# A change to a kernel

A Trainium2 kernel in raw Bass. Each change is traced through the code before it is run; then its result is given, and at the end why.

## The inputs

From the reference program:

~~~python
kernel_name = 'mk_seq_preln_d1_jaxref_r8_dae108'
_drawn_inputs = setup_inputs
def setup_inputs(seed: int=0):
    np.random.seed(seed)
    _w = jnp.asarray
    def _L0_attn_setup():
        import jax, jax.numpy as jnp
        import numpy as np
        HIDDEN = 512
        HEADS = 32
        D_K = HIDDEN // HEADS
        key = jax.random.key(seed)
        ks = jax.random.split(key, 5)
        scale = 1.0 / np.sqrt(HIDDEN)
        x = jax.random.normal(ks[0], (2, 256, HIDDEN), dtype=jnp.float32)
        w_q = jax.random.uniform(ks[1], (HIDDEN, HIDDEN), jnp.float32, -scale, scale)
        w_k = jax.random.uniform(ks[2], (HIDDEN, HIDDEN), jnp.float32, -scale, scale)
        w_v = jax.random.uniform(ks[3], (HIDDEN, HIDDEN), jnp.float32, -scale, scale)
        w_o = jax.random.uniform(ks[4], (HIDDEN, HIDDEN), jnp.float32, -scale, scale)
        return {'x': x, 'w_q': w_q, 'w_k': w_k, 'w_v': w_v, 'w_o': w_o}
    _L0_attn_in = _L0_attn_setup()
    def _L0_ffn_setup():
        import jax, jax.numpy as jnp
        import numpy as np
        H, F, E, K = (512, 800, 8, 2)
        B, S = (1, 64)
        key = jax.random.key(seed)
        k0, k1, k2, k3, k4 = jax.random.split(key, 5)
        x = jax.random.normal(k0, (B, S, H), dtype=jnp.float32)
        gate_w = jax.random.normal(k1, (E, H), dtype=jnp.float32) * 0.02
        w1 = jax.random.normal(k2, (E, F, H), dtype=jnp.float32) * 0.02
        w3 = jax.random.normal(k3, (E, F, H), dtype=jnp.float32) * 0.02
        w2 = jax.random.normal(k4, (E, H, F), dtype=jnp.float32) * 0.02
        return {'x': x, 'gate_w': gate_w, 'w1': w1, 'w2': w2, 'w3': w3}
    _L0_ffn_in = _L0_ffn_setup()
    _d = {'L0_attn_x': _L0_attn_in['x'], 'L0_attn_w_q': _L0_attn_in['w_q'], 'L0_attn_w_k': _L0_attn_in['w_k'], 'L0_attn_w_v': _L0_attn_in['w_v'], 'L0_attn_w_o': _L0_attn_in['w_o'], 'L0_ffn_gate_w': _L0_ffn_in['gate_w'], 'L0_ffn_w1': _L0_ffn_in['w1'], 'L0_ffn_w2': _L0_ffn_in['w2'], 'L0_ffn_w3': _L0_ffn_in['w3']}
    _x0 = _d['L0_attn_x']
    _d['L0_attn_x'] = jax.random.normal(jax.random.fold_in(jax.random.key(seed), 1), (2, 512, 512), dtype=_x0.dtype)
    del _x0
    return _d
def setup_inputs(seed=0):
    import zlib
    import numpy as np
    out = dict(_drawn_inputs(seed))
    spreads = {}
    factors = {'L0_attn_w_q': 5.831,
     'L0_attn_w_k': 4.907,
     'L0_attn_w_v': 3.023,
     'L0_attn_w_o': 3.0,
     'L0_ffn_gate_w': 3.956,
     'L0_ffn_w1': 3.502,
     'L0_ffn_w2': 3.421,
     'L0_ffn_w3': 3.413}
    for name, (base, spread) in spreads.items():
        noise = np.random.default_rng([zlib.crc32(name.encode()), seed]).standard_normal(out[name].shape)
        drawn = base * np.exp(spread * noise) if base else spread * noise
        out[name] = jnp.asarray(drawn.astype(out[name].dtype))
    for name, factor in factors.items():
        out[name] = (out[name] * factor).astype(out[name].dtype)
    return out
~~~

## The kernel

This version passes the check below. Parts that the changes do not touch are left out, as marked.

~~~python
import concourse.bass as bass
from concourse import mybir
from contextlib import ExitStack
P = 128
B, S, HID = 2, 512, 512
NH, D = 32, 16
T = B * S
NT = T // P
TPB = S // P
HC = HID // P
E, F, TOPK = 8, 800, 2
FC = -(-F // P)
# ... lines 13 to 15 left out
NG = B * NH // GH
# ... lines 17 to 35 left out
UNIT = 2 * HC * P
TUNIT = 2 * HC * FTAIL
NU = FC
LOADS = ((0, 2), (2, 4), (4, NU))
W13 = (FC - 1) * UNIT + TUNIT
PARTS = 3
EPS = 1e-5
def moe_layer(nc: bass.Bass, x, wq, wk, wv, wo, gw, w13, w2, w2t, out):
    f32, f32r, bf16 = mybir.dt.float32, mybir.dt.float32r, mybir.dt.bfloat16
    fp16 = mybir.dt.float16
    i32, u32 = mybir.dt.int32, mybir.dt.uint32
    ALU, ACT, AX = mybir.AluOpType, mybir.ActivationFunctionType, mybir.AxisListType
    xn2_dram = nc.dram_tensor("xn2_rows", [1 + T, HID], f32, kind="Internal").ap()
    ctx = ExitStack()
    with ctx:
        def sem(name):
            return ctx.enter_context(nc.semaphore(name))
        def sb(c, name, shape, dt=f32):
            return c.enter_context(nc.sbuf_tensor(name, shape, dt))
        ident = sb(ctx, "ident", [P, P])
        idle_b = sb(ctx, "idle_b", [P, 2 * P], bf16)
        ones_b = sb(ctx, "ones_b", [P, P], bf16)
        before_b = sb(ctx, "before_b", [P, P], bf16)
# ... lines 59 to 64 stand in the diff
        e_before = sb(ctx, "e_before", [P, E, E])
        tile_of = sb(ctx, "tile_of", [P, E, E])
        sub_of = sb(ctx, "sub_of", [P, NSUB])
        full_at = sb(ctx, "full_at", [P, E, SUBS])
        key_bias = sb(ctx, "key_bias", [P, E])
        cap_bias = sb(ctx, "cap_bias", [P, E])
        row_of = sb(ctx, "row_of", [P, P])
        tokens_0 = sb(ctx, "tokens_0", [P, NT])
        from_row_0 = sb(ctx, "from_row_0", [P, 2], u32)
        token_parts = sb(ctx, "token_parts", [P, 2, TOPK, NT])
        dump_1 = sb(ctx, "dump_1", [P, NSUB])
        gw_pad = sb(ctx, "gw_pad", [P, HC, 32])
        chunk_sum = sb(ctx, "chunk_sum", [P, E])
        proj = ExitStack()
        q_hi = sb(proj, "q_hi", [P, NT, S], f32r)
        q_lo = sb(proj, "q_lo", [P, NT, S], f32r)
        k_hi = sb(proj, "k_hi", [P, NT, S], f32r)
        k_lo = sb(proj, "k_lo", [P, NT, S], f32r)
        o_all = q_hi[:, :, :].bitcast(f32)
        wo_sb = q_lo[:, 0:HC, :].bitcast(f32)
        w_raw = [t[:, HC:2 * HC, :].bitcast(f32) for t in (q_lo, k_lo, k_hi)]
        att = ExitStack()
        q_shape, k_shape = [P, 4, S], [P, 4, S]
# ... lines 88 to 117 left out
        wo_hi = sb(tail, "wo_hi", [P, HC, HID], f32r)
# ... lines 119 to 122 left out
        w13_hi = sb(ctx, "w13_hi", [P, (FC - 1) * UNIT], f32r)
        w13_lo = sb(ctx, "w13_lo", [P, (FC - 1) * UNIT], f32r)
# ... lines 125 to 128 left out
        x1 = sb(ctx, "x1", [P, NT, HID])
        xn2 = sb(ctx, "xn2", [P, NT, HID])
        w13_sb = sb(ctx, "w13_sb", [P, W13])
        w2_sb = sb(ctx, "w2_sb", [P, FC, HID])
        w2_lo = sb(ctx, "w2_lo", [P, FC - 1, HID], f32r)
        xg, y_sb = xn2[:, 0:SUBS, :], xn2[:, SUBS:2 * SUBS, :]
        yT = x1[:, :, :].rearrange("p t h -> p (t h)")[:, 0:HC * CAP].rearrange("p (h t) -> p h t", h=HC)
# ... lines 136 to 203 left out
        s_x = [sem(f"s_x{b}") for b in range(B)]
# ... lines 205 to 217 left out
        s_var, s_std = sem("s_var"), sem("s_std")
# ... lines 219 to 226 left out
        s_mx = sem("s_mx")
        s_mt = sem("s_mt")
        s_mr = sem("s_mr")
        s_st = sem("s_st")
        s_ex = sem("s_ex")
        s_pv = sem("s_pv")
        s_or = sem("s_or")
        s_so = [sem(f"s_so{r}") for r in range(2)]
        s_rc = sem("s_rc")
        s_rb = sem("s_rb")
        s_sh = sem("s_sh")
        s_on = sem("s_on")
        s_oc = [sem(f"s_oc{r}") for r in range(2)]
        s_zero, s_zt = sem("s_zero"), sem("s_zt")
        s_tail = sem("s_tail")
        s_init = sem("s_init")
        s_rows = sem("s_rows")
        s_rank_0, s_hot_0, s_inv_0 = (sem(n) for n in ("s_rank_0", "s_hot_0", "s_inv_0"))
        s_sorted, s_xt_0, s_xh_0, s_xl_0 = (sem(n) for n in ("s_sorted", "s_xt_0", "s_xh_0", "s_xl_0"))
        s_hot, s_inv, s_where = sem("s_hot"), sem("s_inv"), sem("s_where")
        s_heavy, s_invw, s_weight = sem("s_heavy"), sem("s_invw"), sem("s_weight")
        s_op, s_res, s_xn2, s_t2, s_t2e, s_lg = (sem(n) for n in ("s_op", "s_res", "s_xn2", "s_t2", "s_t2e", "s_lg"))
        s_lsh, s_lex, s_pick, s_rank, s_slot = (sem(n) for n in ("s_lsh", "s_lex", "s_pick", "s_rank", "s_slot"))
# ... lines 250 to 255 stand in the diff
        s_xt, s_xh, s_xl = (sem(n) for n in ("s_xt", "s_xh", "s_xl"))
        s_ug, s_up, s_silu, s_act = (sem(n) for n in ("s_ug", "s_up", "s_silu", "s_act"))
        s_ah, s_al = (sem(n) for n in ("s_ah", "s_al"))
        s_tail_lo, s_tail_sum = sem("s_tail_lo"), sem("s_tail_sum")
        s_down, s_yt, s_yr, s_ye = (sem(n) for n in ("s_down", "s_yt", "s_yr", "s_ye"))
        s_last = sem("s_last")
        s_add = [sem(f"s_add{m}") for m in range(SUBS)]
        s_now, s_sent = sem("s_now"), sem("s_sent")
        N_CONST = 18
        jobs = []
        for b in range(B):
            if b == 0:
                jobs += [("t", b, i) for i in range(TPB)]
            jobs += [(kind, b, i) for kind in "qk" for i in range(HC)]
            if b == 0:
                jobs += [("v", 0, 0), ("v", 0, 1), ("t", 1, 0), ("v", 0, 2), ("t", 1, 1), ("v", 0, 3),
                         ("t", 1, 2), ("t", 1, 3)]
            else:
                jobs += [("v", b, i) for i in range(TPB)]
        n_of = {j: n for n, j in enumerate(jobs)}
        a_count = [n + 1 for n in range(len(jobs))]
        d_count, c = [], 0
        for j in jobs:
            c += j[0] in "tqk"
            d_count.append(c)
        nj = len(jobs) // B
# ... lines 282 to 346 left out
        def unit_at(u):
            return u * UNIT, UNIT if u < NU - 1 else TUNIT
# ... lines 349 to 364 left out
        def _(sp):
# ... lines 366 to 394 left out
            for s in range(-4, NG + 2):
# ... lines 396 to 441 left out
                if s in (NG - 2, NG - 1):
                    b = s - (NG - 2)
                    sp.wait_ge(s_st, UNITS * (NG - 2))
                    sp.dma_start(x1[:, b * TPB:(b + 1) * TPB, :], x_t[:, b * TPB:(b + 1) * TPB, :]).then_inc(s_x[b], 16)
# ... lines 446 to 449 left out
                        sp.value_load(new_i[0:1, bass.ds(i, 1)], min_val=0, max_val=1))
            def load13(q, e, cond):
                u0, u1 = LOADS[q]
                at = slice(unit_at(u0)[0], sum(unit_at(u1 - 1)))
                sp.dma_start(w13_sb[:, at], w13[bass.ds(e, 1), :, at].rearrange("a p n -> (a p) n"),
                             cond=cond).then_inc(s_w13[q], 16)
            def load2(e, cond):
                sp.dma_start(w2_sb[:, 0:FC - 1, :].rearrange("p c f -> p (c f)"),
                             w2[bass.ds(e, 1), :, :].rearrange("a p n -> (a p) n"), cond=cond).then_inc(s_w2, 16)
                sp.dma_start(w2_sb[0:STACK, FC - 1, :],
                             w2t[bass.ds(e, 1), :, :].broadcast_to([3, FTAIL, HID]), cond=cond).then_inc(s_w2, 16)
            def ahead(i):
                e, new = of_tile(i)
                for q, (_, u1) in enumerate(LOADS):
                    sp.wait_ge(s_lo13, NU * (i - 1) + u1)
                    load13(q, e, new)
                if isinstance(i, int) and i == 1:
                    for m in range(subs_of(1)):
                        sp.wait_ge(s_xg[m], 16 * (landed(1, m) + 1))
                    sp.dma_start(out[0:T, :].rearrange("(n p) h -> p n h", p=P), x1[:, :, :]).then_inc(s_init, 16)
                for h in range(3):
                    sp.wait_ge(s_lo2[h], i)
                load2(e, new)
# ... lines 473 to 479 stand in the diff
                sp.wait_ge(s_xg[m], 16)
            sp.wait_ge(s_tail, 1)
            load2(0, None)
            sp.wait_ge(s_slot, 1)
            for i in range(1, E):
                ahead(i)
            n = tiles_taken(sp)
            with sp.Fori(E, MT) as i:
                with sp.If(i < n):
                    ahead(i)
        @block.gpsimd
        def _(pool):
            pool.memset(idle_b[:, :], 1.0).then_inc(s_idle, 1)
            pool.memset(ident[:, :], 0.0).then_inc(s_zero, 1)
            pool.memset(before_b[:, :], 1.0).then_inc(s_zero, 1)
            pool.memset(rec_row[:, :], 0.0).then_inc(s_zero, 1)
            pool.wait_ge(s_zero, 3)
            pool.affine_select(out=ident[:, :], in_=ident[:, :], compare_op=ALU.not_equal, fill=1.0,
                               base=0, pattern=[[-1, P]], channel_multiplier=1).then_inc(s_const, 1)
            pool.affine_select(out=before_b[:, :], in_=before_b[:, :], compare_op=ALU.is_gt, fill=0.0,
                               base=0, pattern=[[1, P]], channel_multiplier=-1).then_inc(s_const, 1)
            pool.memset(ones_b[:, :], 1.0).then_inc(s_const, 1)
            pool.wait_ge(s_xn, TPB)
# ... lines 503 to 535 left out
            prepare(1)
            pool.wait_ge(s_job, n_of["k", 1, HC - 1] + 1)
            prepare(2)
            pool.wait_ge(s_job, len(jobs))
            prepare(3)
            for g in range(NG):
                pool.wait_ge(s_sh, g + 1)
                if g >= 2:
                    pool.wait_ge(s_oc[g % 2], 16 * (g // 2))
                pool.tensor_tensor(o_norm[:, g % 2, :], o_raw[:, g % 2, :], rec_all[:, :],
                                   ALU.mult).then_inc(s_on, 1)
                if g == 10:
                    pool.wait_ge(s_wo, 16)
                    for c in range(HC):
                        pool.tensor_copy(wo_hi[:, c, :], wo_sb[:, c, :]).then_inc(s_woh, 1)
                    for c in range(HC):
                        pool.wait_ge(s_woh, c + 1)
                        pool.tensor_tensor(wo_lo[:, c, :], wo_sb[:, c, :], wo_hi[:, c, :].bitcast(f32),
                                           ALU.subtract).then_inc(s_wol, 1)
                if g % 2 == 1 and g < NG - 1:
                    c = g // 2
                    for done in s_oc:
                        pool.wait_ge(done, 16 * (c + 1))
                    pool.tensor_copy(o_hi[:, c, :], o_all[:, c, :]).then_inc(s_oh, 1)
# ... lines 560 to 565 stand in the diff
                for m in range(subs_of(i)):
                    rows = rows_of_sub(i, m)
                    pool.indirect_dma_start(
                        out=xg[0:rows, m, :], out_offset=None, in_=xn2_dram[:, :],
                        in_offset=bass.IndirectOffsetOnAxis(ap=at[0:rows, m:m + 1], axis=0)).then_inc(s_xg[m], 16)
            def rows_in(i, count):
                n = subs_of(i)
                pool.tensor_copy(from_now[:, 0:n], from_row[:, bass.ds(sub_at(i), n)]).then_inc(s_now, 1)
                pool.wait_ge(s_now, count)
                pool.tensor_tensor(carrier[:, SUBS:], dump_1[:, 0:1], dump_1[:, 0:1], ALU.add)
                gather(from_now, i)
            def add_rows(i, count):
                n = subs_of(i)
                pool.tensor_copy(to_now[:, 0:n], to_row[:, bass.ds(sub_at(i), n)]).then_inc(s_now, 1)
                pool.wait_ge(s_now, count)
                for m in range(n):
                    rows = rows_of_sub(i, m)
                    pool.wait_ge(s_ye, subs_ahead(i) + m + 1)
                    pool.tensor_tensor(carrier[:, m:m + 1], dump_1[:, 0:1], dump_1[:, 0:1], ALU.add)
                    pool.indirect_dma_start(
                        out=out[:, :], out_offset=bass.IndirectOffsetOnAxis(ap=to_now[0:rows, m:m + 1], axis=0),
                        in_=y_sb[0:rows, m, :], in_offset=None, compute_op=ALU.add).then_inc(s_add[m], 16)
            def added(i):
                for m in range(SUBS):
# ... lines 590 to 593 left out
            pool.wait_ge(s_rows, 16 * (1 + B))
# ... lines 595 to 616 left out
        def _(pe):
# ... lines 618 to 721 left out
            def project(o, t, c0, c1):
# ... lines 723 to 732 left out
                if c1 == HC:
                    last.then_inc(s_op, 1)
# ... lines 735 to 738 left out
            for a, b in steps:
                ga, pa = (NG, 0) if a is None else (2 + a // TPB, a % TPB)
                s, p = divmod(b, TPB)
                group, kc = (s - 1, p + 2) if p < 2 else (s, p - 2)
                done = group_done(a, b)
                if ga < NG and pa == 0 and ga % 2 == 0:
                    pe.wait_ge(s_stack[(ga // 2) % RING], 16 * 12 * (ga // 2 // RING + 1))
                if p == 0 and s < NG:
                    pe.wait_ge(s_row[s % 4], 32 * (s // 4 + 1))
                no_pv = 2 - p if s == 0 and p < 2 else 0
                key_max(ga, 4 * pa)
                keep_warm(ps_o, no_pv)
                key_max(ga, 4 * pa + 1)
                keep_warm(ps_o, no_pv)
                pv(group, kc)
                if done is not None:
                    max_t(done)
                key_max(ga, 4 * pa + 2)
                scores(s, 2 * p)
                keep_warm(ps_o, no_pv)
                key_max(ga, 4 * pa + 3)
                scores(s, 2 * p + 1)
                keep_warm(ps_o, no_pv)
# ... lines 762 to 768 stand in the diff
                    last = pe.transpose(o[:, c * P:(c + 1) * P], xn2[:, t, c * P:(c + 1) * P], ident[:, :])
                last.then_inc(s_t2, 1)
            def chunk_logits(n, t0, t1):
                pe.wait_ge(s_gw, 16)
                pe.wait_ge(s_t2e, t1)
                pe.wait_ge(s_res, TPB + n + 1)
                o = ps4[:, n, 0:(t1 - t0) * P].rearrange("p (t n) -> p t n", t=t1 - t0)
                for c in range(HC):
                    last = pe.matmul(o[32 * c:32 * c + 32, :, :], gw_pad[:, c, :], xn2T[:, t0:t1, c, :],
                                     start=True, stop=True, tile_position=(0, 32 * c))
                last.then_inc(s_part, 1)
            def summed(n, t0, t1):
                pe.wait_ge(s_sum, 1)
                pe.wait_ge(s_or, NG)
                if n == 1:
                    pe.wait_ge(s_res, TPB + 3)
                pe.wait_ge(s_partc, n + 1)
                for t in range(t0, t1):
                    last = pe.matmul(lg_banks[n][:, t * E:(t + 1) * E], lg_t[:, n, (t - t0) * P:(t - t0 + 1) * P],
                                     chunk_sum[:, :], start=True, stop=True)
                last.then_inc(s_lg, 1)
            def logits(t):
                pe.wait_ge(s_t2e, t + 1)
                pe.wait_ge(s_res, NT)
# ... lines 793 to 801 left out
            for t in range(3):
                turned(t)
# ... lines 804 to 807 left out
            turned(3)
            turned(4)
            pe.wait_ge(s_or, NG)
            keep_warm(ps_o, 4)
            turned(5)
            chunk_logits(0, 0, TPB)
            keep_warm(ps_o, 4)
            turned(6)
            summed(0, 0, TPB)
            chunk_logits(1, TPB, NT - 1)
            turned(7)
# ... lines 819 to 865 left out
            def up(i):
# ... lines 867 to 874 left out
                for u in range(NU):
# ... lines 876 to 881 left out
                    pe.wait_ge(s_lo13, NU * i + u + 1)
# ... lines 883 to 887 left out
                    if u < NU - 1:
                        for half, done in ((0, s_ug), (1, s_up)):
                            if u >= 2:
                                pe.wait_ge((s_silu, s_act)[half], NU * i + u - 1)
                            for c in range(HC):
# ... lines 893 to 895 left out
                                last = three(ps4[:, pair + half, 0:cap], w13_hi[:, w], w13_lo[:, w], xgT_hi[:, c, 0:cap],
# ... lines 897 to 991 left out
        def _(a):
            def root(n, t0, t1):
                a.wait_ge(s_var, n)
                a.activation(rstd[:, t0:t1], rstd[:, t0:t1], ACT.Sqrt).then_inc(s_std, 1)
# ... lines 996 to 1004 left out
            root(1, 0, 2)
            a.wait_ge(s_wq0, 16)
            a.activation(w_hi[0][:, :, 0:P], w_raw[0][:, :, 0:P], ACT.Copy).then_inc(s_wqh, 1)
            for n, (kind, b, i) in enumerate(jobs):
                o = job_bank[n]
                if (kind, b, i) == ("q", 0, 0):
# ... lines 1011 to 1013 left out
                    root(3, TPB, NT)
                elif n == 0:
                    root(2, 2, TPB)
# ... lines 1017 to 1026 left out
                if n >= nj and (1, 2) in between[n - nj]:
                    maxima(0)
            for at, b in steps:
                s, p = divmod(b, TPB)
                if p == 1 and s >= 1:
                    g = s - 1
                    a.wait_ge(s_pv, TPB * (g + 1))
                    if g >= 2:
                        a.wait_ge(s_so[g % 2], 16 * (g // 2))
                        a.wait_ge(s_on, g - 1)
                    a.activation(o_raw[:, g % 2, :], ps_o[:, :], ACT.Copy).then_inc(s_or, 1)
                if group_done(at, b) is not None:
                    maxima(group_done(at, b))
                for u in (2 * p, 2 * p + 1):
                    if s < NG:
                        n = s * UNITS + u
                        kc, half = divmod(u, 2)
                        m = s * TPB + kc
                        if m >= 2 and half == 0:
                            a.wait_ge(s_pv, m - 1)
                        a.wait_ge(s_st, n + 1)
                        a.activation(probs_t[:, kc % 2, 2 * half:2 * half + 2, :], ps4[:, 2 * (n % 2):2 * (n % 2) + 2, :],
                                     ACT.Exp, scale=D ** -0.5).then_inc(s_ex, 1)
            def turned(t):
# ... lines 1051 to 1056 stand in the diff
            def split13(i, u):
                first = isinstance(i, int) and i == 0
                a.wait_ge(s_w13[min(u // 2, len(LOADS) - 1)], 16 * (i + 1))
                if not first:
                    a.wait_ge(s_up, NU * (i - 1) + u + 1)
                at = slice(unit_at(u)[0], sum(unit_at(u)))
                if u < NU - 1:
                    a.activation(w13_hi[:, at], w13_sb[:, at], ACT.Copy).then_inc(s_hi13, 1)
                else:
                    a.activation(tail_w[:, :, 0, :], w13_sb[:, at].rearrange("p (c n) -> p c n", c=HC),
                                 ACT.Copy).then_inc(s_hi13, 1)
            root(B + 2, 0, 2)
            root(B + 3, 2, 3)
            root(B + 4, 3, 4)
            for done in s_oc:
                a.wait_ge(done, 16 * NG // 2)
            a.activation(o_hi[:, NG // 2 - 1, :], o_all[:, NG // 2 - 1, :], ACT.Copy).then_inc(s_endh, 1)
# ... lines 1074 to 1087 stand in the diff
            def split2(i, h):
                a.wait_ge(s_w2, 32 * (i + 1))
                downs_done(a, i)
                c = slice(FC // 2, FC) if h else slice(0, FC // 2)
                a.activation(w2_hi[:, c, :], w2_sb[:, c, :], ACT.Copy).then_inc(s_hi2, 1)
            def silu(i, u, cap):
                first = isinstance(i, int) and i == 0
                tail = u == NU - 1
                if tail:
                    a.wait_ge(s_up, NU * (i + 1))
                else:
                    a.wait_ge(s_ug, (NU - 1) * i + u + 1)
                if u >= 2:
                    a.wait_ge(s_act, NU * i + u - 1)
                elif not first:
                    a.wait_ge(s_act, NU * i)
                if tail:
                    a.activation(tail_lo[:, 0:cap], ps4[2 * FTAIL:P, 2 * (u % 2), 0:cap], ACT.Copy).then_inc(s_tail_lo, 1)
                    a.wait_ge(s_tail_sum, i + 1)
                    a.activation(gate[FTAIL:2 * FTAIL, u % 2, 0:cap], tail_sum[0:FTAIL, 0:cap],
                                 ACT.Silu).then_inc(s_silu, 1)
                else:
                    a.activation(gate[:, u % 2, 0:cap], ps4[:, 2 * (u % 2), 0:cap], ACT.Silu).then_inc(s_silu, 1)
# ... lines 1111 to 1135 left out
            def y_out(i, m):
# ... lines 1137 to 1145 left out
                a.activation(y_sb[0:rows, m, :], y_bank(i, m)[0:rows, :], ACT.Copy,
                             scale=inv[0:rows, 1, bass.ds(sub_at(i) + m, 1)]).then_inc(s_ye, 1)
            def step(i):
                cap = cap_of(i)
                follows = isinstance(i, int) and i < LAST
                for u in range(NU):
# ... lines 1152 to 1159 left out
                    if follows and u == 4:
                        split13(i + 1, 0)
                        split13(i + 1, 1)
# ... lines 1163 to 1165 left out
                if follows:
                    for h in range(HC):
                        if h < subs_of(i + 1):
                            rows_hi(i + 1, h)
                        for u in ((2,), (3, 4), (5,), (6,))[h]:
                            split13(i + 1, u)
# ... lines 1172 to 1176 left out
            for u in range(1, NU):
                split13(0, u)
# ... lines 1179 to 1188 left out
            with a.Fori(E, MT) as i:
                with a.If(i < n):
                    for m in range(2):
                        rows_hi(i, m)
                    for u in range(NU):
                        split13(i, u)
                    step(i)
        @block.vector
        def _(v):
            chain, norms = [0], [0]
            def link(ins):
                chain[0] += 1
                ins.then_inc(s_dve, 1)
                v.wait_ge(s_dve, chain[0])
            def spread(x, t0, t1):
                for t in range(t0, t1):
                    ins = v.bn_stats(stats[:, t, :], x[:, t, :])
                link(ins)
            def variance(t0, t1):
                for t in range(t0, t1):
                    ins = v.bn_aggr(aggr[:, t, :], stats[:, t, :])
                link(ins)
                v.tensor_scalar(rstd[:, t0:t1], aggr[:, t0:t1, 1], EPS, None, ALU.add).then_inc(s_var, 1)
            def scaled(to, x, t0, t1, done):
                norms[0] += 1
                v.wait_ge(s_std, norms[0])
                link(v.reciprocal(rstd[:, t0:t1], rstd[:, t0:t1]))
# ... lines 1216 to 1221 stand in the diff
                v.tensor_tensor(w_lo[which][:, :, at], w_raw[which][:, :, at], w_hi[which][:, :, at].bitcast(f32),
                                ALU.subtract).then_inc(s_wl, 1)
            def maximum(g, u2):
                _, _, col = scores_at(u2)
                v.wait_ge(s_sn, g * 16 + u2 + 1)
                v.tensor_reduce(neg_max[:, g % 2, col:col + 1], max_bank(g, u2), AX.X, ALU.max,
                                negate=True).then_inc(s_mx, 1)
            v.wait_ge(s_x[0], 16)
            spread(x_sb, 0, 2)
            variance(0, 2)
            v.wait_ge(s_x_more, 16)
            spread(x_sb, 2, TPB)
            scaled(x_sb, x_sb, 0, 2, s_xn)
            variance(2, TPB)
            v.wait_ge(s_wqh, 1)
            v.tensor_tensor(w_lo[0][:, :, 0:P], w_raw[0][:, :, 0:P], w_hi[0][:, :, 0:P].bitcast(f32),
                            ALU.subtract).then_inc(s_wql, 1)
            scaled(x_sb, x_sb, 2, TPB, s_xn)
            for n, (kind, b, i) in enumerate(jobs):
                if (kind, b, i) == ("q", 0, 0):
                    weights(0)
                    weights(1)
                    weights(2)
# ... lines 1245 to 1247 left out
                    scaled(x_sb, x_sb, TPB, NT, s_xn)
                if kind == "t":
                    v.wait_ge(s_ja, a_count[n])
                    at = slice(i * P, (i + 1) * P)
                    v.tensor_tensor(xnT_lo[:, :, at], job_bank[n].rearrange("p (c t) -> p c t", c=HC),
                                    xnT_hi[:, :, at].bitcast(f32), ALU.subtract).then_inc(s_jd, 1)
                elif kind in "qk":
                    hi, lo = (q_hi, q_lo) if kind == "q" else (k_hi, k_lo)
                    v.wait_ge(s_ja, a_count[n])
                    v.tensor_tensor(lo[:, b * HC + i, :], job_bank[n], hi[:, b * HC + i, :].bitcast(f32),
                                    ALU.subtract).then_inc(s_jd, 1)
# ... lines 1259 to 1261 left out
            def residual(t):
                v.wait_ge(s_x[t // TPB], 32)
                v.wait_ge(s_op, t + 1)
                o = max_bank(t, "projection") if t < TPB else ps4[:, t % TPB, :]
                v.tensor_tensor(x1[:, t, :], o, x1[:, t, :], ALU.add).then_inc(s_res, 1)
            def spread_x1(t0, t1):
                v.wait_ge(s_res, t1)
                spread(x1, t0, t1)
                variance(t0, t1)
            for s in range(0, NG + 2):
# ... lines 1272 to 1274 left out
                for u2 in range(16):
# ... lines 1276 to 1278 left out
                    if u2 == 1 and g >= 0:
                        v.wait_ge(s_so[g % 2], 16 * (g // 2 + 1))
                        v.reciprocal(sum_rec[:, g % 2, :], sum_rec[:, g % 2, :]).then_inc(s_rc, 1)
                        if s == NG - 1:
                            residual(0)
                            v.tensor_reduce(chunk_sum[:, :], ident[:, :].rearrange("p (c k) -> p c k", c=HC)[:, :, 0:E]
                                            .rearrange("p c e -> p e c"), AX.X, ALU.max).then_inc(s_sum, 1)
                        elif s == NG:
                            residual(1)
                            spread_x1(0, 2)
                        elif s == NG + 1:
                            scaled(xn2, x1, 0, 2, s_xn2)
                            residual(2)
                    if u2 == 11 and g >= 0:
                        v.wait_ge(s_rb, 16 * (g + 1))
                        if g >= 1:
                            v.wait_ge(s_on, g)
                        v.stream_shuffle(rec_all[:, :], rec_row[:, :], [1] * 32).then_inc(s_sh, 1)
            spread_x1(2, 3)
            residual(3)
            scaled(xn2, x1, 2, 3, s_xn2)
            spread_x1(3, 4)
            v.wait_ge(s_endh, 1)
            v.tensor_tensor(o_lo[:, NG // 2 - 1, :], o_all[:, NG // 2 - 1, :], o_hi[:, NG // 2 - 1, :].bitcast(f32),
                            ALU.subtract).then_inc(s_endl, 1)
            scaled(xn2, x1, 3, 4, s_xn2)
# ... lines 1305 to 1311 stand in the diff
            wide = lambda a: a.unsqueeze(2).broadcast_to([P, NT, E])
            def split13(i, u):
                v.wait_ge(s_hi13, NU * i + u + 1)
                if not (isinstance(i, int) and i == 0):
                    v.wait_ge(s_up, NU * (i - 1) + u + 1)
                at = slice(unit_at(u)[0], sum(unit_at(u)))
                if u < NU - 1:
                    v.tensor_tensor(w13_lo[:, at], w13_sb[:, at], w13_hi[:, at].bitcast(f32),
                                    ALU.subtract).then_inc(s_lo13, 1)
                else:
# ... lines 1322 to 1329 stand in the diff
                    ins = v.max(top[:, t, :], lg[:, t, :])
                link(ins)
                for t in tiles:
                    ins = v.max_index(top_i[:, t, :], top[:, t, :], lg[:, t, :])
            link(ins)
            link(v.tensor_copy(top_f[:, :, :], top_i[:, :, :]))
            for k in range(TOPK):
                ins = v.tensor_tensor(pick[:, k, :, :], e_of[:, :, :], wide(top_f[:, :, k]), ALU.is_equal)
            link(ins)
            v.tensor_tensor(picks[:, :, :], pick[:, 0, :, :], pick[:, 1, :, :], ALU.add).then_inc(s_pick, 1)
            v.tensor_tensor(gap[:, :], top[:, :, 1], top[:, :, 0], ALU.subtract).then_inc(s_lsh, 1)
            link(v.tensor_tensor(tokens[:, :, :], token_parts[:, 0, :, :], token_parts[:, 1, :, :], ALU.add))
            v.tensor_tensor(tokens_0[:, :], tokens[:, 0, :], picks[:, :, 0], ALU.mult)
            rank_0 = ps_m[:, 0:NT * E].rearrange("p (t e) -> p t e", e=E)[:, :, 0]
            v.wait_ge(s_rank_0, 1)
            link(v.tensor_scalar(sub_0[:, :], rank_0, float(P), None, ALU.is_ge))
            v.tensor_tensor(token_of_0[:, :, 1], tokens_0[:, :], sub_0[:, :], ALU.mult)
            link(v.scalar_tensor_tensor(row_0[:, :], sub_0[:, :], -float(P), rank_0, ALU.mult, ALU.add))
            v.tensor_tensor(token_of_0[:, :, 0], tokens_0[:, :], token_of_0[:, :, 1], ALU.subtract)
            v.tensor_tensor(row_hot_0[:, :, :], row_of[:, :].unsqueeze(1).broadcast_to([P, NT, P]),
                            row_0[:, :].unsqueeze(2).broadcast_to([P, NT, P]), ALU.is_equal).then_inc(s_hot_0, 1)
            v.wait_ge(s_rank, 1)
            count_e = ps2[:, 0, 0:E]
            per_expert = lambda a: a.unsqueeze(1).broadcast_to([P, NT, E])
            link(v.scalar_tensor_tensor(key[:, :], count_e, float(E), key_bias[:, :], ALU.mult, ALU.add))
# ... lines 1355 to 1359 left out
            link(v.scalar_tensor_tensor(cap_e[:, :], place[:, :], -float(STEP), cap_bias[:, :], ALU.mult, ALU.add))
            link(v.tensor_tensor(over[:, :], count_e, cap_e[:, :], ALU.subtract))
            v.tensor_tensor(beyond[:, 0, :, :], ps_m[:, 0:NT * E].rearrange("p (t e) -> p t e", e=E),
                            per_expert(cap_e[:, :]), ALU.subtract).then_inc(s_sorted, 1)
# ... lines 1364 to 1366 left out
            link(v.tensor_tensor(c_bef[:, :, :], e_before[:, :, :],
                                 c_f[:, :].unsqueeze(1).broadcast_to([P, E, E]), ALU.mult))
            link(v.tensor_reduce(first[:, :], c_bef[:, :, :], AX.X, ALU.add))
            link(v.tensor_tensor(ends[:, :], first[:, :], c_f[:, :], ALU.add))
            v.tensor_scalar(over_at[:, :], first[:, :], float(CAP_MORE), float(P * MORE_AT), ALU.mult, ALU.add)
            link(v.scalar_tensor_tensor(base_e[:, :], place[:, :], float(SUBS * P), cap_e[:, :], ALU.mult, ALU.add))
            v.tensor_tensor(slot_e[:, :, :], beyond[:, 0, :, :], per_expert(base_e[:, :]), ALU.add)
            link(v.tensor_tensor(jump[:, :], over_at[:, :], base_e[:, :], ALU.subtract))
            link(v.scalar_tensor_tensor(beyond[:, 1, :, :], beyond[:, 0, :, :], 0.0, per_expert(jump[:, :]),
                                        ALU.is_ge, ALU.mult))
            link(v.tensor_tensor(slot_e[:, :, :], slot_e[:, :, :], beyond[:, 1, :, :], ALU.add))
            for k in range(TOPK):
                ins = v.tensor_tensor(slot_p[:, k, :, :], pick[:, k, :, :], slot_e[:, :, :], ALU.mult)
# ... lines 1380 to 1384 left out
            v.scalar_tensor_tensor(slot_row[:, :, :], slot_sub[:, :, :], -float(P), slot_f[:, :, :], ALU.mult, ALU.add)
            def experts_of_tiles():
# ... lines 1387 to 1390 left out
                link(v.tensor_tensor(owner[:, 1, :, :], owner[:, 0, :, :], e_of[:, :, :], ALU.mult))
# ... lines 1392 to 1395 left out
                link(v.tensor_tensor(new_f[:, 1:MT], tile_f[:, 1:MT], tile_f[:, 0:MT - 1], ALU.subtract))
# ... lines 1397 to 1403 left out
            def tokens_of(k):
                v.tensor_tensor(token_of[:, k, :, :], sub_hot[:, k, :, :],
                                tokens[:, k, :].unsqueeze(2).broadcast_to([P, NT, NSUB]), ALU.mult)
# ... lines 1407 to 1409 left out
            def tables():
# ... lines 1411 to 1413 left out
                link(v.scalar_tensor_tensor(empty[:, :], inv[:, 0, :], 0.0, dump_1[:, :], ALU.is_equal, ALU.mult))
                v.scalar_tensor_tensor(to_row[:, :], inv[:, 0, :], -1.0, empty[:, :],
                                       ALU.add, ALU.add).then_inc(s_where, 1)
            def token_weights():
                v.wait_ge(s_lex, 1)
                link(v.tensor_scalar(wrec[:, :], second[:, :], 1.0, None, ALU.add))
                link(v.reciprocal(wtok[:, 0, :], wrec[:, :]))
                link(v.tensor_tensor(wtok[:, 1, :], wtok[:, 0, :], second[:, :], ALU.mult))
                link(v.tensor_copy(parts[:, 0, :, :], wtok[:, :, :]))
                link(v.tensor_tensor(w_rest[:, 0, :, :], wtok[:, :, :], parts[:, 0, :, :], ALU.subtract))
                link(v.tensor_copy(parts[:, 1, :, :], w_rest[:, 0, :, :]))
                link(v.tensor_tensor(w_rest[:, 1, :, :], w_rest[:, 0, :, :], parts[:, 1, :, :], ALU.subtract))
                link(v.tensor_copy(parts[:, 2, :, :], w_rest[:, 1, :, :]))
            def weights_of(k):
                for n in range(PARTS):
                    ins = v.tensor_tensor(weight_of[:, k, :, n, :], sub_hot[:, k, :, :],
                                          parts[:, n, k, :].unsqueeze(2).broadcast_to([P, NT, NSUB]), ALU.mult)
# ... lines 1431 to 1436 left out
            def split2(i, h):
# ... lines 1438 to 1440 left out
                v.tensor_tensor(w2_lo[:, c, :], w2_sb[:, c, :], w2_hi[:, c, :].bitcast(f32),
                                ALU.subtract).then_inc(s_lo2[h], 1)
                if h:
                    at = slice(FTAIL, 2 * FTAIL)
                    v.tensor_tensor(w2_hi[at, FC - 1, :], w2_sb[at, FC - 1, :], w2_hi[at, FC - 1, :].bitcast(f32),
                                    ALU.subtract).then_inc(s_lo2[2], 1)
            def rows_lo(i, m):
# ... lines 1448 to 1452 left out
                v.tensor_tensor(xgT_lo[:, :, at], rows_bank(i, m).rearrange("p (c t) -> p c t", c=HC)[:, :, 0:rows],
                                xgT_hi[:, :, at].bitcast(f32), ALU.subtract).then_inc(s_xl, 1)
            def gated(i, u, cap):
# ... lines 1456 to 1466 left out
                if u < NU - 1:
                    v.tensor_tensor(act[:, u % 2, 0:cap], gate[:, u % 2, 0:cap], ps4[:, pair + 1, 0:cap],
                                    ALU.mult).then_inc(s_act, 1)
                else:
                    at = slice(FTAIL, 2 * FTAIL)
                    v.tensor_tensor(act[at, u % 2, 0:cap], gate[at, u % 2, 0:cap], tail_sum[at, 0:cap],
                                    ALU.mult).then_inc(s_act, 1)
            def inner_lo(i, u, cap):
                v.wait_ge(s_ah, NU * i + u + 1)
                downs_done(v, i)
                if u < NU - 1:
                    v.tensor_tensor(act_lo[:, u, 0:cap], act[:, u % 2, 0:cap], act_hi[:, u, 0:cap].bitcast(f32),
                                    ALU.subtract).then_inc(s_al, 1)
                else:
                    at = slice(FTAIL, 2 * FTAIL)
                    v.tensor_tensor(act_hi[2 * FTAIL:STACK, u, 0:cap], act[at, u % 2, 0:cap], act_hi[at, u, 0:cap].bitcast(f32),
                                    ALU.subtract).then_inc(s_al, 1)
            def step(i):
                opening, second = (isinstance(i, int) and i == n for n in range(2))
                cap = cap_of(i)
                for u in range(NU):
# ... lines 1488 to 1490 left out
                    if opening and u <= NU - 3:
                        split13(0, u + 2)
# ... lines 1493 to 1498 left out
                    if second and u == 0:
                        token_weights()
                        weights_of(0)
                    if second and u == 1:
                        weights_of(1)
                    if second and u == 2:
                        weights_in()
                    if u in (3, 4):
                        split2(i, u - 3)
                    if u == NU - 2:
                        inner_lo(i, u, cap)
                inner_lo(i, NU - 1, cap)
                if isinstance(i, int) and i < LAST:
                    for m in range(SUBS):
                        if m < subs_of(i + 1):
                            rows_lo(i + 1, m)
                        for u in ((0, 1), (2, 3), (4, 5, 6))[m]:
                            split13(i + 1, u)
            v.wait_ge(s_sent, 1)
            subs_hot()
            rows_lo(0, 0)
            for half, (ready, done) in enumerate(((s_xh_0, s_xl_0), (s_xh, s_xl))):
                v.wait_ge(ready, half + 1)
# ... lines 1522 to 1527 stand in the diff
            rows_of(0)
            for i in range(E):
                step(i)
            n = tiles_taken(v)
            with v.Fori(E, MT) as i:
                with v.If(i < n):
                    for m in range(2):
                        rows_lo(i, m)
                    for u in range(NU):
                        split13(i, u)
                    step(i)
def kernel(L0_attn_x, L0_attn_w_q, L0_attn_w_k, L0_attn_w_v, L0_attn_w_o,
           L0_ffn_gate_w, L0_ffn_w1, L0_ffn_w2, L0_ffn_w3):
    import numpy as np
    import concourse.bacc as bacc
    from concourse.bass_utils import run_bass_kernel_spmd
    def rows_first(w_t):
        r, n = w_t.shape
        return np.ascontiguousarray(w_t.reshape(r // P, P, n).transpose(1, 0, 2).reshape(P, -1))
    order = np.array([(8 * c + 4 * half + 2 * p + par) * D + d for c in range(HC)
                      for par in range(2) for d in range(D) for half in range(2) for p in range(2)])
    w1, w2, w3 = (np.asarray(w) for w in (L0_ffn_w1, L0_ffn_w2, L0_ffn_w3))
    main = (FC - 1) * P
# ... lines 1551 to 1573 left out
    return r.results[0]["out"][:T].reshape(B, S, HID)
~~~

## The check

Each version is built for the chip and then run in the instruction-level simulator with its race detector on. The run must end, and the outputs must be finite and agree with the reference within bounds. A version can fail by a data race, a semaphore race, a deadlock, NaN or inf, wrong values, a read of memory that it has not written, or a refusal by the build. The simulator fills memory that was never written with NaN and refuses most reads of bytes that still belong to an earlier tile.

## Change 1, to the kernel above

~~~diff
--- before.py
+++ after.py
@@ -59,6 +59,7 @@
         stats = sb(ctx, "stats", [P, NT, 6])
         aggr = sb(ctx, "aggr", [P, NT, 2])
         rstd = sb(ctx, "rstd", [P, NT])
+        shift = sb(ctx, "shift", [P, NT])
         neg_max = sb(ctx, "neg_max", [P, 2, 4 * GH])
         max_rows = sb(ctx, "max_rows", [4 * GH, 2, P], f32r)
         e_of = sb(ctx, "e_of", [P, NT, E])
@@ -250,6 +251,7 @@
         s_w13 = [sem(f"s_w13_{q}") for q in range(len(LOADS))]
         s_w2 = sem("s_w2")
         s_hi13, s_lo13 = sem("s_hi13"), sem("s_lo13")
+        s_shift, s_xna = sem("s_shift"), sem("s_xna")
         s_hi2 = sem("s_hi2")
         s_lo2 = [sem(f"s_lo2_{h}") for h in range(3)]
         s_xg = [sem(f"s_xg{m}") for m in range(SUBS)]
@@ -473,7 +475,9 @@
             for q in range(len(LOADS)):
                 load13(q, 0, None)
             for b in range(B):
-                sp.wait_ge(s_xn2, TPB * (b + 1))
+                sp.wait_ge(s_xn2, TPB + b)
+                if b == 1:
+                    sp.wait_ge(s_xna, TPB - 1)
                 sp.dma_start(xn2_dram[1:1 + T, :].rearrange("(n p) h -> p n h", p=P)[:, b * TPB:(b + 1) * TPB, :],
                              xn2[:, b * TPB:(b + 1) * TPB, :]).then_inc(s_rows, 16)
             for m in range(subs_of(0)):
@@ -560,6 +564,10 @@
                     pool.wait_ge(s_oh, c + 1)
                     pool.tensor_tensor(o_lo[:, c, :], o_all[:, c, :], o_hi[:, c, :].bitcast(f32),
                                        ALU.subtract).then_inc(s_ol, 1)
+            pool.wait_ge(s_hi13, 1)
+            pool.wait_ge(s_op, NT)
+            pool.tensor_tensor(w13_lo[:, 0:UNIT], w13_sb[:, 0:UNIT], w13_hi[:, 0:UNIT].bitcast(f32),
+                               ALU.subtract).then_inc(s_lo13, 1)
             pool.wait_ge(s_pv, TPB * NG)
             pool.memset(w2_sb[:, FC - 1, :], 0.0).then_inc(s_tail, 1)
             def gather(at, i):
@@ -762,7 +770,10 @@
                 if b in FILL:
                     projection(*FILL[b])
             def turned(t):
-                pe.wait_ge(s_xn2, t + 1)
+                if TPB <= t < NT - 1:
+                    pe.wait_ge(s_xna, t - TPB + 1)
+                else:
+                    pe.wait_ge(s_xn2, min(t, TPB) + 1)
                 max_bank_free(pe, t, "router")
                 o = max_bank(t, "router")
                 for c in range(HC):
@@ -1051,6 +1062,10 @@
                 a.wait_ge(s_t2, t + 1)
                 a.activation(xn2T[:, t, :, :], max_bank(t, "router").rearrange("p (c t) -> p c t", c=HC),
                              ACT.Copy).then_inc(s_t2e, 1)
+            def normalised(t):
+                a.wait_ge(s_shift, t - TPB + 1)
+                a.activation(xn2[:, t, :], x1[:, t, :], ACT.Identity, bias=shift[:, t:t + 1],
+                             scale=rstd[:, t:t + 1]).then_inc(s_xna, 1)
             def parts_out(n, tiles):
                 a.wait_ge(s_part, n + 1)
                 a.activation(lg_t[:, n, 0:tiles * P], ps4[:, n, 0:tiles * P], ACT.Copy).then_inc(s_partc, 1)
@@ -1074,14 +1089,17 @@
             for t in range(3):
                 turned(t)
             root(B + 5, 4, 5)
+            split13(0, 0)
+            normalised(4)
             root(B + 6, 5, 6)
             turned(3)
-            split13(0, 0)
+            normalised(5)
+            turned(4)
             root(B + 7, 6, 7)
-            turned(4)
             turned(5)
+            normalised(6)
+            root(B + 8, 7, 8)
             parts_out(0, TPB)
-            root(B + 8, 7, 8)
             turned(6)
             parts_out(1, TPB - 1)
             turned(7)
@@ -1216,6 +1234,12 @@
                 for t in range(t0, t1):
                     v.tensor_scalar(to[:, t, :], x[:, t, :], aggr[:, t, 0:1], rstd[:, t:t + 1],
                                     ALU.subtract, ALU.mult).then_inc(done, 1)
+            def shifted(t):
+                norms[0] += 1
+                v.wait_ge(s_std, norms[0])
+                link(v.reciprocal(rstd[:, t:t + 1], rstd[:, t:t + 1]))
+                v.scalar_tensor_tensor(shift[:, t:t + 1], aggr[:, t, 0:1], -1.0, rstd[:, t:t + 1],
+                                       ALU.mult, ALU.mult).then_inc(s_shift, 1)
             def weights(which):
                 v.wait_ge(s_wh, which + 1)
                 at = slice(P if which == 0 else 0, HID)
@@ -1305,7 +1329,7 @@
             for t in range(TPB, NT):
                 residual(t)
                 if t > TPB:
-                    scaled(xn2, x1, t - 1, t, s_xn2)
+                    shifted(t - 1)
                 spread_x1(t, t + 1)
             scaled(xn2, x1, NT - 1, NT, s_xn2)
             v.wait_ge(s_const, N_CONST)
@@ -1322,8 +1346,6 @@
                     v.tensor_tensor(tail_w[:, :, 1, :], w13_sb[:, at].rearrange("p (c n) -> p c n", c=HC),
                                     tail_w[:, :, 0, :].bitcast(f32), ALU.subtract).then_inc(s_lo13, 1)
             for n, tiles in enumerate((range(TPB), range(TPB, NT - 1), range(NT - 1, NT))):
-                if n == 1:
-                    split13(0, 0)
                 v.wait_ge(s_lg, n + 1)
                 lg = lg_banks[n][:, 0:NT * E].rearrange("p (t e) -> p t e", e=E)
                 for t in tiles:
@@ -1522,6 +1544,7 @@
                 at = xgT_lo[:, 2 * half:2 * half + 2, P:2 * P]
                 v.tensor_tensor(at, ps2[:, half, 0:2 * P].rearrange("p (c t) -> p c t", c=2),
                                 xgT_hi[:, 2 * half:2 * half + 2, P:2 * P].bitcast(f32), ALU.subtract).then_inc(done, 1)
+            v.wait_ge(s_lo13, 1)
             split13(0, 1)
             tokens_of(0)
             tokens_of(1)
~~~

### Trace

1. Hunks in order:
 - New SBUF tensor `shift` [P, NT], 32 bytes per partition.
 - New semaphores `s_shift`, `s_xna`.
 - SP: the `xn2_dram` stores wait `s_xn2` at 4 and 5; the second also waits `s_xna` at 3.
 - Pool: computes `w13_lo[:, 0:UNIT]` after `s_hi13` 1 and `s_op` 8, incrementing `s_lo13`.
 - PE `turned`: tiles 4..6 wait on `s_xna`, the others on `s_xn2`.
 - ACT: new `normalised(t)` writes `xn2[:, t]`.
 - ACT: `split13(0, 0)`, the roots and the `turned` calls are reordered.
 - DVE: new `shifted(t)`, used for tiles 4..6 instead of `scaled`.
 - DVE: its `split13(0, 0)` is removed, and a wait on `s_lo13` 1 precedes `split13(0, 1)`.

2. Counts on `s_xn2`. DVE's `scaled(xn2, ...)` runs for tiles 0,1 (2 increments), 2, 3 and finally 7, which totals 5. PE waits `min(t, TPB) + 1`: 1, 2, 3, 4 for t = 0..3, and 5 for t = 7. Tiles 4, 5, 6 wait `s_xna` at 1, 2, 3, and ACT increments it once per tile in that order. SP's b = 0 waits 4, which covers tiles 0..3. Its b = 1 waits 5 plus `s_xna` 3, which covers 7 and 4..6. Every reader of `xn2` in the diff waits for its own tile.

3. Arithmetic. `shifted` computes (mean * -1) * rstd, and ACT computes x1 * rstd + shift, which equals (x1 - mean) * rstd. The Trainium skill (ScalarE: Activation LUTs) gives `func(scale * in + bias)` with [128,1] pointer operands and one fused rounding, and lists identity as filler in every table set. Could a different rounding flip a top-2 choice? The difference is of the order of an fp32 rounding, so only a near tie could move. That remains a small risk.

4. Who writes `shift` and `rstd` before ACT reads them? `link(v.reciprocal(rstd...))` waits on its own completion, then `scalar_tensor_tensor` reads the finished `rstd` and carries `.then_inc(s_shift, 1)`. `aggr[:, t, 0:1]` was linked in `variance`. `a.wait_ge(s_shift, t - TPB + 1)` gives 1, 2, 3. `x1[:, t]` comes from `residual(t)`; `spread_x1` waits `s_res` at t+1 before reading it, and `shifted(t)` follows. Later roots write other columns of `rstd`. All operands are in SBUF at partition 0, with fp32 columns. Closed.

5. `norms[0]` and `s_std`. `scaled` and `shifted` each add one, in the same sequence as before: root(B+5) serves tile 4, B+6 tile 5, B+7 tile 6, B+8 tile 7. One root increments `s_std` per count. Closed.

6. Does the ACT/DVE/PE cycle still run?
 - DVE: residual 4, spread 4, residual 5, shifted 4, spread 5, residual 6, shifted 5, spread 6, residual 7, shifted 6, spread 7, scaled 7.
 - ACT: root5, split13, norm4, root6, turned3, norm5, turned4, root7, turned5, norm6, root8, parts0, turned6, parts1, turned7 (root numbers here are offsets from B).
 - norm4 needs residual 5, which the old root6 before turned3 needed too. norm5 needs root6 and residual 6; old root7 before turned4 also needed residual 6.
 - turned5 needs PE's transpose 5, hence `s_xna` 2, which has been given. norm6 needs root7 and residual 7. root8 needs spread 7, right after shifted 6.
 - parts0 needs `chunk_logits(0)`, whose waits are `s_gw` 16, `s_t2e` 4 and `s_res` 5. turned6 needs `s_xna` 3. `summed(0)` needs `s_partc` 1, already issued by parts0.
 - `chunk_logits(1)` needs `s_t2e` 7, given by turned6. PE's turned(7) needs `s_xn2` 5, for which DVE needs root8.
 No printed edge points backwards. No projection is printed after PE's `turned(3)`, so projections 4..7 lie in the omitted lines or in FILL, ahead of it. `max_bank_free` is omitted.

7. Can ACT's early `split13(0, 0)` block? It waits `s_w13[0]` at 16, from SP's `load13(0, 0, None)`, which is issued before SP's `xn2` waits. Waits before that load in SP's omitted lines are not known. No printed one depends on the roots now queued behind the split.

8. Is the early write to `w13_hi[:, 0:UNIT]` safe against an earlier occupant? Previously `turned(3)` preceded it, which meant PE was past its projections. Now root(B+5) precedes it, which needs residual 4 and so `s_op` 5. Projection 4 belongs to batch 1 and contracts chunks 4..7, the last being `NG // 2 - 1` (`s_endh`, `s_endl`). Thus at `s_op` 5 every `o_hi`/`o_lo` chunk and `wo_hi`/`wo_lo` exists, and all reads of `o_all` (in `q_hi`) and `wo_sb` (in `q_lo`) have finished.
 `w13_hi` is 6 * 1024 * 4 = 24 KiB. `q_hi` is 8 * 512 * 4 = 16 KiB, and `wo_sb` is 8 KiB. If `w13_hi` begins where `proj` began, it covers the bytes of both, and the write is ordered against their reads. If its first 4 KiB lay over `wo_hi` or chunks 4..7 of `o_hi`, projections 5..7 would race. The close of the stacks and lines 119 to 122 are left out, so this is open; the size match favours the first layout.

9. Pool's write to `w13_lo`. `pool.wait_ge(s_op, NT)` orders it after every projection. By the Trainium skill (TensorE: Matmul & The Clock Gate), matmuls complete in program order, so earlier PE reads are done too. `pool.wait_ge(s_hi13, 1)` gives `w13_hi` and, through ACT's wait, the landed `w13_sb`. The operand form is that of the existing pool `wo_lo` subtraction: SBUF only, fp32 in and f32r out, so the ban on GpSimd touching PSUM is not met.

10. Two incrementers on `s_lo13`. Pool gives the first increment. DVE waits for 1 before its own first, in `split13(0, 1)`, so value 1 always means unit 0 and value 2 means units 0 and 1. PE waits u + 1 and SP's `ahead(1)` waits 2 before reloading `w13_sb`; both are covered. The later `split13(1, 0)` on DVE waits `s_up` 1, after PE has read unit 0. No semaphore race.

11. Does the Pool wait close a cycle? `s_op` 8 needs chunks up to 6 from pool work already issued, and chunk 7 from ACT and DVE. `s_tail` comes later, but SP waits for it only after its w13 loads and row stores. Pool's gathers wait `s_rows`, given by SP without `s_tail`. DVE's `s_lo13` wait follows `s_sent`. No cycle.

12. Memory reuse for `xn2` tiles 4..6: ACT writes after `shifted(t)`, which follows residual(t+1), the very point where DVE wrote them before. Later ACT writes through `y_sb` (tiles 3..5) follow the row stores as before.

13. Weighing: counts, values and queue order close on printed lines. The riskiest new access is ACT's earlier write of `w13_hi[:, 0:UNIT]`, bounded by root(B+5) and so by `s_op` 5. It likely closes if the tensor sits over `q_hi`, as its 24 KiB suggests. The residual fault would be a data race there, with a hidden SP wait second. The forecast is a pass.

Verdict before the run: it passes the check (chance of passing: 72 in 100).

### Result

The version passed the check. It also gave the right result on a Trainium2 chip.

## Why change 1 passed

A near version failed with a data race:

~~~text
RaceCondition: Single-core race (core 0)
WRITE(w13_lo) without proper synchronization with prior op READ(wo_hi) which is PE instruction #1261, but this WRITE is only synchronized with PE instructions through #1252.
Prior Instruction I-3442 :  PE Matmult out=[dt.float32@ps4_set+1536:[[2048, 128], [1, 512]]] in=[dt.float32r@wo_hi_set:[[2048, 128], [1, 512]], dt.float32r@o_lo_set+2432:[[4096, 128], [1, 128]]] start_tensor_calc=False stop_tensor_calc=False tile_size=(128, 128) tile_position=(0, 0) 
[cut]
~~~

From that version to this one:

~~~diff
--- before.py
+++ after.py
@@ -566,4 +566,5 @@
                                        ALU.subtract).then_inc(s_ol, 1)
             pool.wait_ge(s_hi13, 1)
+            pool.wait_ge(s_op, NT)
             pool.tensor_tensor(w13_lo[:, 0:UNIT], w13_sb[:, 0:UNIT], w13_hi[:, 0:UNIT].bitcast(f32),
                                ALU.subtract).then_inc(s_lo13, 1)
~~~

The place where this could most easily break is Pool's early write of `w13_lo[:, 0:UNIT]`. In the near version it was held only by `pool.wait_ge(s_hi13, 1)`. The message shows that `w13_lo` shares bytes with `wo_hi`: the write was synchronized with PE only through instruction #1252, while PE #1261, a projection matmul into `ps4` that reads `wo_hi` and `o_lo`, was still unordered.

The wait on `s_hi13` cannot cover that read. ACT's `split13(0, 0)` now follows `root(B + 5, 4, 5)`, which needs `residual(4)` and so only `s_op` 5. Projections 5 to 7 may still be reading `wo_hi`.

The added `pool.wait_ge(s_op, NT)` closes it. `project` increments `s_op` once per finished tile (`if c1 == HC: last.then_inc(s_op, 1)`), so 8 means all eight projections have completed. Matmuls complete in program order, by the skill's TensorE page, so earlier reads of `wo_hi` are finished as well.

The removed DVE `split13(0, 0)` stood after `residual(NT - 1)`, whose `v.wait_ge(s_op, t + 1)` gave the same protection. The deciding rule, that a write must be ordered after another engine's earlier read of the same bytes, comes from the message.

ACT's early write of `w13_hi[:, 0:UNIT]` was not the access reported, and this version's race-checked run passed with it.

The trace in hindsight. The forecast was right. Step 9 decided it: `pool.wait_ge(s_op, NT)` orders Pool's write after every projection, which is what the near version lacked. Step 13 ranked ACT's `w13_hi` write as riskiest; the access that the near version shows racing is Pool's `w13_lo` write. Step 8 argued the `w13_hi` layout from a size match, a guess resting on left-out lines; the run settles that doubt, since no race was reported there. Steps 6 and 7 left `max_bank_free` and SP's omitted waits open; the pass settles both for this program. Step 3's doubt about near ties is settled for the inputs checked. Recounting gives `s_xn2` 5, `s_xna` 3 and `w13_hi` 24 KiB, as traced.

To carry over. When a split is moved to another engine and earlier in time, find which tensors last held its output's bytes, and check that the new engine waits for the last reader of them, as the old engine's place in its queue did implicitly.
